# A change to a kernel

A Trainium2 kernel in raw Bass. Each change is traced through the code before it is run; then its result is given, and at the end why.

## The inputs

From the reference program:

~~~python
kernel_name = 'mk_metaformer_d4_conv_nhwc768_r4_90e6b5'
~~~

The reference program's inputs, by name, type and shape:

~~~text
x: float32 [1, 16, 16, 192]
L0_conv_wq: float32 [12, 16, 192]
L0_conv_bq: float32 [12, 16]
L0_conv_wk: float32 [12, 16, 192]
L0_conv_bk: float32 [12, 16]
L0_conv_wv: float32 [12, 16, 192]
L0_conv_bv: float32 [12, 16]
L0_conv_rel_pos_h: float32 [31, 16]
L0_conv_rel_pos_w: float32 [31, 16]
L0_conv_proj_w: float32 [192, 192]
L0_conv_proj_b: float32 [192]
L0_ffn_Wg: float32 [192, 8]
L0_ffn_W1: float32 [8, 192, 768]
L0_ffn_b1: float32 [8, 768]
L0_ffn_W2: float32 [8, 768, 192]
L0_ffn_b2: float32 [8, 192]
L1_conv_qkv_w: float32 [192, 576]
L1_conv_qkv_b: float32 [576]
L1_conv_proj_w: float32 [192, 192]
L1_conv_proj_b: float32 [192]
L1_conv_rel_pos_h: float32 [63, 16]
L1_conv_rel_pos_w: float32 [63, 16]
L1_ffn_Wr: float32 [192, 8]
L1_ffn_br: float32 [8]
L1_ffn_Wfc: float32 [8, 192, 768]
L1_ffn_bfc: float32 [8, 768]
L1_ffn_Wproj: float32 [8, 768, 192]
L1_ffn_bproj: float32 [8, 192]
L2_conv_qkv_w: float32 [192, 576]
L2_conv_qkv_b: float32 [576]
L2_conv_proj_w: float32 [192, 192]
L2_conv_proj_b: float32 [192]
L2_conv_rel_pos_h: float32 [63, 16]
L2_conv_rel_pos_w: float32 [63, 16]
L2_ffn_ln1_w: float32 [192]
L2_ffn_ln2_w: float32 [192]
L2_ffn_c_attn_w: float32 [576, 192]
L2_ffn_c_proj_w: float32 [192, 192]
L2_ffn_w_g: float32 [8, 192]
L2_ffn_c_fc: float32 [8, 192, 768]
L2_ffn_c_proj_e: float32 [8, 768, 192]
L3_conv_gate_w: float32 [8, 192]
L3_conv_w1: float32 [8, 768, 192]
L3_conv_b1: float32 [8, 768]
L3_conv_w2: float32 [8, 192, 768]
L3_conv_b2: float32 [8, 192]
L3_conv_ws1: float32 [768, 192]
L3_conv_bs1: float32 [768]
L3_conv_ws2: float32 [192, 768]
L3_conv_bs2: float32 [192]
L3_ffn_Wg_s: float32 [1, 192, 384]
L3_ffn_Wu_s: float32 [1, 192, 384]
L3_ffn_Wd_s: float32 [1, 384, 192]
L3_ffn_Wg_r: float32 [8, 192, 384]
L3_ffn_Wu_r: float32 [8, 192, 384]
L3_ffn_Wd_r: float32 [8, 384, 192]
L3_ffn_W_router: float32 [192, 8]
L3_ffn_expert_bias: float32 [8]
~~~

## The kernel

This version passes the check below. Parts that the changes do not touch are left out, as marked.

~~~python
from contextlib import ExitStack
import concourse.bass as bass
from concourse import mybir
F32 = mybir.dt.float32
U32 = mybir.dt.uint32
ALU = mybir.AluOpType
ACT = mybir.ActivationFunctionType
AX = mybir.AxisListType
P = 128
SIDE = 16
T = SIDE * SIDE
TT = T // P
C = 192
KC = 2
CH = C // KC
NH = 12
HD = C // NH
SLOT = 64
PAIRS = NH // 2
GROUPS = NH // 4
REL = 2 * SIDE - 1
RELS = 2 * REL
RELW = RELS * NH
RELH = RELW // KC
E = 8
HB = 3
CAP = 64
NEG = -3.0e38
CONST = {}
_at = 0
for _name, _n in (("ident", P), ("earlier", P), ("ones", P), ("iota", E), ("onehot", TT * 2 * SIDE), ("rowhot", TT * SIDE),
                  ("causal", TT * T)):
    CONST[_name] = slice(_at, _at + _n)
    _at += _n
CONST_W = _at
ATTN = (dict(rel=True, eps=1e-6), dict(rel=True, eps=1e-6), dict(rel=True, eps=1e-6), dict(rel=False, eps=1e-5))
MOE = (
    dict(n=8, act="relu", b=True, rbias=False, over_all=True, cap=False, eps=1e-5),
    dict(n=8, act="gelu_tanh", b=True, rbias=True, over_all=False, cap=False, eps=1e-5),
    dict(n=8, act="gelu", b=False, rbias=False, over_all=False, cap=True, eps=1e-5),
    dict(n=9, act="gelu", b=True, rbias=False, over_all=False, cap=False, eps=1e-6),
    dict(n=9, act="glu", b=False, rbias=True, over_all=False, cap=False, eps=1e-5),
)
BASE = [sum(m["n"] for m in MOE[:i]) for i in range(len(MOE) + 1)]
FUNC = {"relu": ACT.Relu, "gelu_tanh": ACT.Gelu_apprx_tanh, "gelu": ACT.Gelu, "glu": ACT.Silu}
BLOCKS = (("attn", 0), ("moe", 0), ("attn", 1), ("moe", 1), ("attn", 2), ("attn", 3), ("moe", 2), ("moe", 3), ("moe", 4))
def metaformer_kernel(nc, a, out):
    ctx = ExitStack()
    with ctx:
        def sb(name, shape, dt=F32):
            return ctx.enter_context(nc.sbuf_tensor(name, shape, dt))
        def sem(name):
            return ctx.enter_context(nc.semaphore(name))
# ... lines 54 to 61 left out
        xn = sb("xn", [P, TT, C])
        xT = sb("xT", [CH, KC, T])
        consts = sb("consts", [P, CONST_W])
        ident = consts[:, CONST["ident"]]
# ... lines 66 to 80 left out
        smask = sb("smask", [P, 2, TT, 2, T])
        nmax = sb("nmax", [P, 2, TT, 2])
        rsum = sb("rsum", [P, 2, TT, 2])
        rinv = sb("rinv", [P, 2, TT, 2])
        probs = sb("probs", [P, 2, TT, 2, T])
        pT = sb("pT", [P, 2, TT, 2, T])
        oT = sb("oT", [P, GROUPS, T])
        w1 = [sb(f"w1_{s}", [CH, KC * 768]) for s in range(2)]
        w2 = [sb(f"w2_{s}", [P, 2 * HB * C]) for s in range(2)]
        wr = sb("wr", [CH, 5, KC, E])
        rbias = sb("rbias", [P, 2, TT, E])
        b1 = sb("b1", [P, 3, 9 * 2 * HB])
        b2 = sb("b2", [9, 3, C])
        lnw = sb("lnw", [CH, 2, KC])
        hid = sb("hid", [P, 2 * HB, T])
# ... lines 96 to 101 left out
        expl = sb("expl", [P, TT, E])
        first = sb("first", [P, TT, E])
        sel = sb("sel", [P, TT, E])
        chosen = sb("chosen", [P, TT, E])
        den = sb("den", [P, TT])
        rden = sb("rden", [P, TT])
        valid = sb("valid", [P, TT, E])
        gates = sb("gates", [P, TT, E + 1])
        gT = sb("gT", [E + 1, T])
        scratch = nc.dram_tensor("rel_scratch", [3, T, RELW], F32, kind="Internal").ap()
        bank = [ctx.enter_context(nc.psum_tensor(f"bank{i}", [P, 512], F32)) for i in range(8)]
        B_QT0, B_QK, B_REL, B_V = 0, (1, 2), (3, 4, 5, 6), 7
        B_KT, B_QT = (0, 1, 2), (3, 4, 5)
        B_S, B_PT, B_O, B_PROJ = ((6, 7), (0, 1)), (2, 3), (4, 5, 4), 2
        B_H, B_Y, B_R, B_B2, B_LN = (0, 1, 2), (3, 4), 5, 6, 7
        x_in, c_in = sem("x_in"), sem("consts_in")
        aw_in = [sem(f"attn_weights_in{i}") for i in range(4)]
        mw_in = [sem(f"moe_small_in{i}") for i in range(5)]
        slot_in = [sem(f"expert_weights_in{s}") for s in range(2)]
        rel_out = [sem(f"rel_to_dram{t}") for t in range(TT)]
        rel_in = [sem(f"rel_from_dram{t}") for t in range(TT)]
        y_out = sem("result_out")
        dve_own, pool_own = sem("dve_own"), sem("pool_own")
        pool_ready = sem("pool_constants_ready")
        kst_ready = sem("k_onehots_ready")
# ... lines 127 to 139 left out
        proj_psum = sem("proj_psum")
        r_psum, negm_ready, expl_ready = sem("router_psum"), sem("neg_logit_max_ready"), sem("exp_logits_ready")
        sel_ready, pos_psum, gates_ready = sem("selection_ready"), sem("positions_psum"), sem("gates_ready")
        gT_psum, gT_ready, b2_psum = sem("gatesT_psum"), sem("gatesT_ready"), sem("b2_psum")
        h_psum, h_ready = sem("hidden_psum"), sem("hidden_ready")
        silu_ready, glu_ready = sem("silu_ready"), sem("glu_ready")
        y_psum, acc_done = sem("expert_out_psum"), sem("expert_out_added")
        def rel_ap(i, t, along):
            step_h, step_w = SIDE * RELW, RELW
            if along == 0:
                first_at, step_h = t * (SIDE // TT) * NH, step_h + NH
            else:
                first_at, step_w = REL * NH, step_w + NH
            return bass.AP(scratch.tensor, i * T * RELW + t * P * RELW + first_at,
                           [[step_h, SIDE // TT], [step_w, SIDE], [1, SIDE * NH]])
        def rel_keys_ap(kh):
            return bass.AP(scratch.tensor, kh * (RELW - NH) + (REL + SIDE - 1) * NH,
                           [[NH, SIDE], [SIDE * RELW, SIDE], [1, NH]])
        def rel_loads(n):
            return 16 * (1 + SIDE // TT) + 32 * n
        block = ctx.enter_context(nc.Block())
        @block.sync
        def _(sp):
            def load_expert(m, j, i):
                g = BASE[m] + i
                s = g % 2
                e = 2 * j + i
                if m or not isinstance(j, int) or j:
                    sp.wait_ge(y_psum, 2 * (2 * j + g - 1))
                n2 = a[f"M{m}_w2"].shape[2]
                sp.dma_start(w1[s][:, :], a[f"M{m}_w1"][bass.ds(e, 1)].rearrange("a p n -> (a p) n"))\
                    .then_inc(slot_in[s], 16)
                sp.dma_start(w2[s][:, 0:n2], a[f"M{m}_w2"][bass.ds(e, 1)].rearrange("a p n -> (a p) n"))\
                    .then_inc(slot_in[s], 16)
            def load_attn(i):
                sp.dma_start(wqkv[:, i], a[f"A{i}_wqkv"]).then_inc(aw_in[i], 16)
                sp.dma_start(wproj[:, i], a[f"A{i}_wproj"]).then_inc(aw_in[i], 16)
                if ATTN[i]["rel"]:
                    sp.dma_start(bq_col[:, i], a[f"A{i}_bq"]).then_inc(aw_in[i], 16)
                    sp.dma_start(reltab[:, i], a[f"A{i}_reltab"]).then_inc(aw_in[i], 16)
                    sp.dma_start(bqkv[:, i], a[f"A{i}_bqkv"].partition_broadcast(P)).then_inc(aw_in[i], 16)
                    sp.dma_start(bproj[:, i], a[f"A{i}_bproj"].partition_broadcast(P)).then_inc(aw_in[i], 16)
            def load_small(m):
                sp.dma_start(wr[:, m], a[f"M{m}_wr"]).then_inc(mw_in[m], 16)
                if MOE[m]["rbias"]:
                    for t in range(TT):
                        sp.dma_start(rbias[:, m // 4, t], a[f"M{m}_rbias"].partition_broadcast(P)).then_inc(mw_in[m], 16)
                if MOE[m]["b"]:
                    n = MOE[m]["n"]
                    k = (0, 1, None, 2)[m]
                    sp.dma_start(b1[:, k, 0:n * 2 * HB], a[f"M{m}_b1"]).then_inc(mw_in[m], 16)
                    sp.dma_start(b2[0:n, k], a[f"M{m}_b2"]).then_inc(mw_in[m], 16)
            sp.dma_start(x[:, :, :], a["x"].rearrange("(t p) c -> p t c", p=P)).then_inc(x_in, 16)
            sp.dma_start(consts[:, :], a["consts"]).then_inc(c_in, 16)
            load_attn(0)
            load_small(0)
            nrel = 0
            for kind, n in BLOCKS:
                if kind == "attn":
                    if n < 3:
                        for i in range(2):
                            load_expert(n, 0, i)
                        if n < 2:
                            load_attn(n + 1)
                            load_small(n + 1)
                        else:
                            load_attn(3)
                            for m in (2, 3, 4):
                                load_small(m)
                            sp.dma_start(lnw[:, :, :], a["lnw"]).then_inc(mw_in[2], 16)
                    if ATTN[n]["rel"]:
                        for t in range(TT):
                            sp.wait_ge(rel_dve, TT * n + t + 1)
                            sp.wait_ge(rel_act, TT * n + t + 1)
                            sp.dma_start(scratch[n, t * P:(t + 1) * P, :], relall[:, t].rearrange("p r n -> p (r n)"))\
                                .then_inc(rel_out[t], 16)
                        for t in range(TT):
                            sp.wait_ge(rel_out[t], 16 * (n + 1))
                            if n == 0 and t == 0:
                                sp.wait_ge(rel_out[1], 16)
                            for along in range(1 if n == 0 else 2):
                                sp.dma_start(rel[:, t, along].rearrange("p r n -> p (r n)"), rel_ap(n, t, along))\
                                    .then_inc(rel_in[t], 16)
                            for k in range(SIDE // TT if n == 0 else 0):
                                sp.dma_start(rel[k * SIDE:(k + 1) * SIDE, t, 1], rel_keys_ap(t * (SIDE // TT) + k))\
                                    .then_inc(rel_in[t], 16)
                else:
                    if n > 2:
                        for i in range(2):
                            load_expert(n, 0, i)
                    with sp.Fori(1, E // 2) as j:
                        for i in range(2):
                            load_expert(n, j, i)
                    if MOE[n]["n"] > E:
                        load_expert(n, E // 2, 0)
            sp.wait_ge(acc_done, 2 * BASE[-1])
            sp.dma_start(out.rearrange("(t p) c -> p t c", p=P), x[:, :, :]).then_inc(y_out, 16)
            sp.wait_ge(y_out, 16)
        @block.gpsimd
        def _(pool):
            own = [0]
            def then(ins):
                own[0] += 1
                ins.then_inc(pool_own, 1)
            def ln(n):
                pool.wait_ge(var_ready, n + 1)
                pool.tensor_tensor(rstd[:, :], var_eps[:, :], minus_half[:, :], ALU.pow).then_inc(rstd_ready, 1)
            pool.memset(minus_half[:, :], -0.5).then_inc(pool_own, 1)
            pool.wait_ge(pool_own, 1)
            ln(0)
            pool.memset(q_st[:, :, :, :], 0.0).then_inc(pool_ready, 1)
            pool.memset(k_st[:, :, :, :], 0.0).then_inc(pool_ready, 1)
            pool.memset(v_st[:, :, :, :], 0.0).then_inc(pool_ready, 1)
            pool.memset(kT[:, :, :, :], 0.0).then_inc(pool_ready, 1)
            pool.memset(gates[:, :, E:E + 1], 1.0).then_inc(pool_ready, 1)
            pool.wait_ge(c_in, 16)
            pool.wait_ge(pool_ready, 2)
            for t in range(TT):
                at = CONST["onehot"].start + t * 2 * SIDE
                oh = consts[:, at:at + SIDE].unsqueeze(1).broadcast_to([P, NH, SIDE])
                pool.tensor_copy(k_st[:, t, :, HD:HD + SIDE], oh).then_inc(kst_ready, 1)
                at = CONST["rowhot"].start + t * SIDE
                oh = consts[:, at:at + SIDE].unsqueeze(1).broadcast_to([P, NH, SIDE])
                pool.tensor_copy(q_st[:, t, :, HD + SIDE:HD + 2 * SIDE], oh).then_inc(kst_ready, 1)
            def attn(n):
                if n == 1:
                    pool.wait_ge(kT_psum, 3)
                    for t in range(TT):
                        at = CONST["onehot"].start + t * 2 * SIDE + SIDE
                        oh = consts[:, at:at + SIDE].unsqueeze(1).broadcast_to([P, NH, SIDE])
                        pool.tensor_copy(k_st[:, t, :, HD + SIDE:HD + 2 * SIDE], oh).then_inc(kst_ready, 1)
                if ATTN[n]["rel"]:
                    for t in range(TT):
                        pool.wait_ge(rel_in[t], rel_loads(n))
                        for along in range(2):
                            side = k_st if n == 0 and along else q_st
# ... lines 276 to 278 left out
                else:
                    pool.wait_ge(qT_psum, 3 * n)
                    pool.memset(q_st[:, :, :, HD:HD + 2 * SIDE], 0.0).then_inc(q_rel_ready, 1)
                for p in range(PAIRS):
                    g = n * PAIRS + p
                    pool.wait_ge(rinv_ready, g + 1)
                    for t in range(TT):
                        pr = probs[:, p % 2, t]
# ... lines 287 to 295 left out
                        ln(nln)
                        nln += 1
                    attn(n)
                else:
                    ln(nln)
                    nln += 1
        @block.scalar
        def _(act):
            def x_transposed(k, weight):
                act.wait_ge(xT_psum, k + 1)
                if weight is None:
                    act.activation(xT[:, :, :].rearrange("p k t -> p (k t)"), bank[B_LN][0:CH, :], ACT.Copy).then_inc(xT_ready, 1)
                else:
                    act.wait_ge(mw_in[2], 32)
                    act.activation(xT[:, 0], bank[B_LN][0:CH, 0:T], ACT.Copy, scale=lnw[:, weight, 0:1])
                    act.activation(xT[:, 1], bank[B_LN][0:CH, T:2 * T], ACT.Copy, scale=lnw[:, weight, 1:2]).then_inc(xT_ready, 1)
            def attn(n):
                if ATTN[n]["rel"]:
                    for t in range(TT):
                        act.wait_ge(rel_psum, 4 * n + 2 * t + 2)
                        act.activation(relall[:, t, :, NH // 2:NH],
                                       bank[B_REL[2 * t + 1]][:, 0:RELH].rearrange("p (r n) -> p r n", n=NH // 2),
                                       ACT.Copy).then_inc(rel_act, 1)
                if n == 0:
                    act.wait_ge(pool_ready, 4)
                for b in range(3):
                    act.wait_ge(kT_psum, 3 * n + b + 1)
                    act.activation(kT[0:SLOT, 2 * b:2 * b + 2, 0, :],
                                   bank[B_KT[b]][0:SLOT, :].rearrange("p (a t) -> p a t", a=2), ACT.Copy).then_inc(kT_act, 1)
                for b in (0, 2):
                    act.wait_ge(qT_psum, 3 * n + b + 1)
                    act.activation(qT[:, 2 * b:2 * b + 2, :].rearrange("p a t -> p (a t)"), bank[B_QT[b]][:, :], ACT.Copy).then_inc(qT_act, 1)
                def exps(p):
                    for t in range(TT):
                        act.wait_ge(nmax_ready, 2 * (n * PAIRS + p) + t + 1)
                        for h in range(2):
                            src = smask[:, p % 2, t, h] if n == 3 else bank[B_S[p % 2][t]][:, h * T:(h + 1) * T]
                            act.activation(probs[:, p % 2, t, h], src, ACT.Exp, bias=nmax[:, p % 2, t, h:h + 1],
                                           accum_out=rsum[:, p % 2, t, h:h + 1]).then_inc(exp_ready, 1)
                exps(0)
                exps(1)
                for p in range(PAIRS):
                    act.wait_ge(pT_psum, n * PAIRS + p + 1)
                    act.activation(pT[:, p % 2, 0].rearrange("p h t -> p (h t)"), bank[B_PT[0]][:, :], ACT.Copy).then_inc(pT_act, 1)
                    if p + 2 < PAIRS:
                        exps(p + 2)
                    if p % 2:
                        g = p // 2
                        act.wait_ge(o_psum, n * PAIRS + p + 1)
                        act.activation(oT[:, g, :], bank[B_O[g]][:, 0:T], ACT.Copy).then_inc(o_ready, 1)
            def moe(m):
                cfg = MOE[m]
                act.wait_ge(negm_ready, m + 1)
                for t in range(TT):
                    act.activation(expl[:, t, :], logits[:, t, :], ACT.Exp, bias=nmax_l[:, t:t + 1]).then_inc(expl_ready, 1)
                if cfg["b"]:
                    act.wait_ge(mw_in[m], {0: 48, 1: 80, 3: 48}[m])
                def expert(j, i):
                    g = BASE[m] + i
                    for b in range(HB):
                        act.wait_ge(h_psum, 3 * (2 * j + g) + b + 1)
                        if cfg["act"] == "glu":
                            act.activation(silu_g[:, b, :], bank[B_H[b]][:, 0:T], ACT.Silu).then_inc(silu_ready, 1)
                        elif not cfg["b"]:
                            act.activation(hid[:, 2 * b:2 * b + 2, :].rearrange("p c t -> p (c t)"), bank[B_H[b]][:, :],
                                           FUNC[cfg["act"]]).then_inc(h_ready, 1)
                        else:
                            k = (0, 1, None, 2)[m]
                            for c in range(2):
                                at = (2 * j + i) * 2 * HB + 2 * b + c
                                ins = act.activation(hid[:, 2 * b + c, :], bank[B_H[b]][:, c * T:(c + 1) * T],
                                                     FUNC[cfg["act"]], bias=b1[:, k, bass.ds(at, 1)])
                            ins.then_inc(h_ready, 1)
                for i in range(2):
                    expert(0, i)
                    if cfg["b"] and i == 0:
                        k = (0, 1, None, 2)[m]
                        act.wait_ge(gT_psum, (k + 1))
                        act.activation(gT[0:cfg["n"], :], bank[B_R][0:cfg["n"], T:2 * T], ACT.Copy).then_inc(gT_ready, 1)
                with act.Fori(1, E // 2) as j:
                    for i in range(2):
                        expert(j, i)
                if cfg["n"] > E:
                    expert(E // 2, 0)
# ... lines 380 to 385 left out
        def _(pe):
            def x_transposed(k, n):
                if k == 0:
                    pe.wait_ge(c_in, 16)
                for t in range(TT):
                    pe.wait_ge(xn_ready, 2 * n + t + 1)
                    for c in range(KC):
                        ins = pe.transpose(bank[B_LN][0:CH, c * T + t * P:c * T + (t + 1) * P],
                                           xn[:, t, c * CH:(c + 1) * CH], ident)
                ins.then_inc(xT_psum, 1)
            def attn(n, k):
                pe.wait_ge(aw_in[n], 96 if ATTN[n]["rel"] else 32)
                pe.wait_ge(xT_ready, k + 1)
                if ATTN[n]["rel"]:
# ... lines 400 to 441 left out
                def scores(p):
# ... lines 443 to 452 left out
                    for t in range(TT):
                        pe.matmul(bank[B_S[p % 2][t]][:, :], qT[:, p, t * P:(t + 1) * P],
                                  kT[:, p].rearrange("p h t -> p (h t)"), start=True, stop=True).then_inc(s_psum, 1)
                scores(0)
                scores(1)
# ... lines 458 to 483 left out
                    pe.wait_ge(o_ready, GROUPS * n + g + 1)
                for t in range(TT):
                    for g in range(GROUPS):
                        ins = pe.matmul(bank[B_PROJ][:, t * C:(t + 1) * C], oT[:, g, t * P:(t + 1) * P], wproj[:, n, g, :],
                                        start=(g == 0), stop=(g == GROUPS - 1))
                ins.then_inc(proj_psum, 1)
            def moe(m, k):
                cfg = MOE[m]
                pe.wait_ge(mw_in[m], {0: 48, 1: 80, 2: 32, 3: 48, 4: 48}[m])
                pe.wait_ge(xT_ready, k + 1)
                for t in range(TT):
                    for c in range(KC):
                        ins = pe.matmul(bank[B_R][:, t * E:(t + 1) * E], xT[:, c, t * P:(t + 1) * P], wr[:, m, c, :],
                                        start=(c == 0), stop=(c == KC - 1))
                ins.then_inc(r_psum, 1)
                def expert(j, i):
                    g = BASE[m] + i
                    s = g % 2
                    glu = cfg["act"] == "glu"
                    pe.wait_ge(slot_in[s], 32 * (j + g // 2 + 1))
                    for b in range(HB):
                        for c2 in range(2):
                            at = (2 * b + c2) * P
                            for c in range(KC):
                                ins = pe.matmul(bank[B_H[b]][:, c2 * T:(c2 + 1) * T], w1[s][:, c * 768 + at:c * 768 + at + P],
                                                xT[:, c, :], start=(c == 0), stop=(c == KC - 1))
                        ins.then_inc(h_psum, 1)
                    pe.wait_ge(acc_done, 2 * (2 * j + g))
                    nc2 = HB if glu else 2 * HB
                    for t in range(TT):
                        for c in range(nc2):
                            if t == 0 and glu:
                                pe.wait_ge(glu_ready, 3 * (2 * j + g - BASE[4]) + c + 1)
                            if t == 0 and not glu and c % 2 == 0:
                                pe.wait_ge(h_ready, 3 * (2 * j + g) + c // 2 + 1)
                            ins = pe.matmul(bank[B_Y[t]][:, 0:C], hid[:, c, t * P:(t + 1) * P], w2[s][:, c * C:(c + 1) * C],
                                            start=(c == 0), stop=(c == nc2 - 1))
                        ins.then_inc(y_psum, 1)
                for i in range(2):
                    expert(0, i)
                    if i == 0 and cfg["cap"]:
                        pe.wait_ge(sel_ready, 1)
                        earlier, ones = consts[:, CONST["earlier"]], consts[:, CONST["ones"]]
                        pe.matmul(bank[B_R][:, 64:64 + E], earlier, sel[:, 0, :], start=True, stop=True)
                        pe.matmul(bank[B_R][:, 64 + E:64 + 2 * E], ones, sel[:, 0, :], start=True, stop=False)
                        pe.matmul(bank[B_R][:, 64 + E:64 + 2 * E], earlier, sel[:, 1, :], start=False, stop=True)\
                            .then_inc(pos_psum, 1)
                    if cfg["b"]:
                        kb = (0, 1, None, 2)[m]
                        n = cfg["n"]
                        if i == 0:
                            pe.wait_ge(gates_ready, m + 1)
                            for t in range(TT):
                                ins = pe.transpose(bank[B_R][0:n, T + t * P:T + (t + 1) * P], gates[:, t, 0:n], ident)
                            ins.then_inc(gT_psum, 1)
                        else:
                            pe.wait_ge(gT_ready, kb + 1)
                            for t in range(TT):
                                ins = pe.matmul(bank[B_B2][:, t * C:(t + 1) * C], gT[0:n, t * P:(t + 1) * P], b2[0:n, kb, :],
                                                start=True, stop=True)
                            ins.then_inc(b2_psum, 1)
                with pe.Fori(1, E // 2) as j:
                    for i in range(2):
                        expert(j, i)
                if cfg["n"] > E:
                    expert(E // 2, 0)
# ... lines 550 to 557 left out
        def _(dve):
            own = [0]
            def then(ins):
                own[0] += 1
                ins.then_inc(dve_own, 1)
            def settle():
                dve.wait_ge(dve_own, own[0])
            def ln(n, src, eps, dst=xn):
                for t in range(TT):
                    then(dve.bn_stats(stats[:, t, :], src[:, t, :]))
                settle()
                for t in range(TT):
                    then(dve.bn_aggr(moments[:, t, :], stats[:, t, :]))
                settle()
                dve.tensor_scalar(var_eps[:, :], moments[:, :, 1], eps, None, ALU.add).then_inc(var_ready, 1)
                dve.wait_ge(rstd_ready, n + 1)
                for t in range(TT):
                    dve.tensor_scalar(dst[:, t, :], src[:, t, :], moments[:, t, 0:1], rstd[:, t:t + 1],
                                      ALU.subtract, ALU.mult).then_inc(xn_ready, 1)
            def attn(n):
# ... lines 578 to 625 left out
                def row_max(p):
                    for t in range(TT):
                        dve.wait_ge(s_psum, 2 * (n * PAIRS + p) + t + 1)
                        s = bank[B_S[p % 2][t]][:, :].rearrange("p (h k) -> p h k", h=2)
                        if n == 3:
                            at = CONST["causal"].start + t * T
                            mask = consts[:, at:at + T].unsqueeze(1).broadcast_to([P, 2, T])
                            then(dve.tensor_tensor(smask[:, p % 2, t], s, mask, ALU.add))
                            settle()
                            s = smask[:, p % 2, t]
                        dve.tensor_reduce(nmax[:, p % 2, t, :], s, AX.X, ALU.max, negate=True).then_inc(nmax_ready, 1)
                def recip(p):
                    dve.wait_ge(exp_ready, 4 * (n * PAIRS + p + 1))
                    dve.reciprocal(rinv[:, p % 2].rearrange("p t h -> p (t h)"), rsum[:, p % 2].rearrange("p t h -> p (t h)"))\
                        .then_inc(rinv_ready, 1)
# ... lines 641 to 643 left out
                for p in range(PAIRS):
                    if p + 1 < PAIRS:
                        recip(p + 1)
                    dve.wait_ge(pT_psum, n * PAIRS + p + 1)
                    dve.tensor_copy(pT[:, p % 2, 1].rearrange("p h t -> p (h t)"), bank[B_PT[1]][:, :]).then_inc(pT_dve, 1)
                    if p + 2 < PAIRS:
                        row_max(p + 2)
# ... lines 651 to 656 left out
            def moe(m):
# ... lines 658 to 669 left out
                settle()
                dve.tensor_scalar(nmax_l[:, :], top8[:, :, 0], -1.0, None, ALU.mult).then_inc(negm_ready, 1)
                for t in range(TT):
                    then(dve.max_index(top_i[:, t, :], top8[:, t, :], logits[:, t, :]))
# ... lines 674 to 679 left out
                for t in range(TT):
                    ins = dve.scalar_tensor_tensor(sel[:, t, :], iota, top_f[:, t, 1:2], first[:, t, :], ALU.is_equal, ALU.add)
                    if cfg["cap"] and t:
                        ins.then_inc(sel_ready, 1)
                    else:
                        then(ins)
                settle()
                if cfg["cap"]:
                    dve.wait_ge(sel_ready, 1)
                dve.wait_ge(expl_ready, 2 * (m + 1))
                then(dve.tensor_tensor(chosen[:, :, :], expl[:, :, :], sel[:, :, :], ALU.mult))
                settle()
                then(dve.tensor_reduce(den[:, :], (expl if cfg["over_all"] else chosen)[:, :, :], AX.X, ALU.add))
                settle()
                then(dve.reciprocal(rden[:, :], den[:, :]))
                settle()
                if cfg["cap"]:
                    dve.wait_ge(pos_psum, 1)
                    then(dve.tensor_scalar(valid[:, :, :], bank[B_R][:, 64:64 + TT * E].rearrange("p (t e) -> p t e", t=TT),
                                           float(CAP), None, ALU.is_lt))
                    settle()
                    then(dve.tensor_tensor(chosen[:, :, :], chosen[:, :, :], valid[:, :, :], ALU.mult))
                    settle()
                for t in range(TT):
                    ins = dve.tensor_scalar(gates[:, t, 0:E], chosen[:, t, :], rden[:, t:t + 1], None, ALU.mult)
                    if t == 0:
                        then(ins)
                ins.then_inc(gates_ready, 1)
                settle()
                dve.wait_ge(gates_ready, m + 1)
                def expert(j, i):
                    g = BASE[m] + i
                    if cfg["act"] == "glu":
                        for b in range(HB):
                            dve.wait_ge(silu_ready, 3 * (2 * j + i) + b + 1)
                            dve.tensor_tensor(hid[:, b, :], silu_g[:, b, :], bank[B_H[b]][:, T:2 * T], ALU.mult)\
                                .then_inc(glu_ready, 1)
                    for t in range(TT):
                        dve.wait_ge(y_psum, 2 * (2 * j + g) + t + 1)
                        dve.scalar_tensor_tensor(x[:, t, :], bank[B_Y[t]][:, 0:C], gates[:, t, bass.ds(2 * j + i, 1)],
                                                 x[:, t, :], ALU.mult, ALU.add).then_inc(acc_done, 1)
                if m == 2:
                    then(dve.tensor_tensor(x[:, :, :], x[:, :, :], tln[:, :, :], ALU.add))
                    settle()
                for i in range(2):
                    expert(0, i)
                if cfg["b"]:
                    k = (0, 1, None, 2)[m]
                    dve.wait_ge(b2_psum, k + 1)
                    dve.wait_ge(acc_done, 2 * (BASE[m] + 2))
                    then(dve.tensor_tensor(x[:, :, :], bank[B_B2][:, 0:TT * C].rearrange("p (t c) -> p t c", t=TT), x[:, :, :], ALU.add))
                    settle()
# ... lines 732 to 734 left out
                if cfg["n"] > E:
                    expert(E // 2, 0)
                dve.wait_ge(acc_done, 2 * BASE[m + 1])
            dve.wait_ge(x_in, 16)
            nln = 0
# ... lines 740 to 751 left out
def _layout(i):
    import numpy as np
    def rows(w):
        return np.ascontiguousarray(w.reshape(KC, CH, -1).transpose(1, 0, 2))
    def heads_padded(w):
        p = np.zeros((GROUPS, 4, 32, w.shape[1]), w.dtype)
        p[:, :, :HD] = w.reshape(GROUPS, 4, HD, -1)
        return np.ascontiguousarray(p.reshape(GROUPS, P, -1).transpose(1, 0, 2))
    def rel_table(th, tw, n):
        t = np.zeros((NH // KC, HD, RELS, NH // KC), th.dtype)
        tw = tw[:REL]
        both = np.concatenate([th[:REL], tw if n else tw[::-1]], 0).T
        for h in range(NH // KC):
            t[h, :, :, h] = both
        return np.ascontiguousarray(t.reshape(CH, RELH))
    def up(w):
        return np.ascontiguousarray(w.reshape(w.shape[0], KC, CH, -1).transpose(0, 2, 1, 3).reshape(w.shape[0], CH, -1))
    def down(w):
        n = w.shape[0]
        return np.ascontiguousarray(w.reshape(n, -1, P, C).transpose(0, 2, 1, 3).reshape(n, P, -1))
    def cols(b):
        return np.ascontiguousarray(b.reshape(b.shape[0], -1, P).transpose(2, 0, 1).reshape(P, -1))
# ... lines 774 to 786 left out
    w1 = [i["L0_ffn_W1"], i["L1_ffn_Wfc"], i["L2_ffn_c_fc"],
          np.concatenate([i["L3_conv_w1"], i["L3_conv_ws1"][None]], 0).transpose(0, 2, 1)]
    w2 = [i["L0_ffn_W2"], i["L1_ffn_Wproj"], i["L2_ffn_c_proj_e"],
          np.concatenate([i["L3_conv_w2"], i["L3_conv_ws2"][None]], 0).transpose(0, 2, 1)]
# ... lines 791 to 801 left out
    a["lnw"] = np.ascontiguousarray(np.stack([i["L2_ffn_ln1_w"], i["L2_ffn_ln2_w"]], 0).reshape(2, KC, CH).transpose(2, 0, 1))
    c = np.zeros((P, CONST_W), np.float32)
    c[:, CONST["ident"]] = np.eye(P)
    c[:, CONST["earlier"]] = np.triu(np.ones((P, P)), 1)
    c[:, CONST["ones"]] = 1.0
    c[:, CONST["iota"]] = np.arange(E)
    tok = np.arange(T)
    hot = np.zeros((T, 2, SIDE), np.float32)
    hot[tok, 0, SIDE - 1 - tok // SIDE] = 1.0
    hot[tok, 1, SIDE - 1 - tok % SIDE] = 1.0
    c[:, CONST["onehot"]] = hot.reshape(TT, P, 2 * SIDE).transpose(1, 0, 2).reshape(P, -1)
    row = (tok[:, None] // SIDE == np.arange(SIDE)).astype(np.float32)
    c[:, CONST["rowhot"]] = row.reshape(TT, P, SIDE).transpose(1, 0, 2).reshape(P, -1)
# ... lines 815 to 818 left out
def kernel(**inputs):
# ... lines 820 to 825 left out
    for name, v in _layout({k: _np.asarray(v) for k, v in inputs.items()}).items():
        v = _np.ascontiguousarray(v)
        arrays[f"in_{name}_dram"] = v
        args[name] = nc.dram_tensor(f"in_{name}_dram", v.shape, _mybir.dt.from_np(v.dtype), kind="ExternalInput").ap()
    out = nc.dram_tensor("out_dram", (T, C), F32, kind="ExternalOutput").ap()
# ... lines 831 to 834 left out
~~~

## The check

Each version is built for the chip and then run in the instruction-level simulator with its race detector on. The run must end, and the outputs must be finite and agree with the reference within bounds. A version can fail by a data race, a semaphore race, a deadlock, NaN or inf, wrong values, a read of memory that it has not written, or a refusal by the build. The simulator fills memory that was never written with NaN and refuses most reads of bytes that still belong to an earlier tile.

## Change 1, to the kernel above

~~~diff
--- before.py
+++ after.py
@@ -28,7 +28,7 @@
 NEG = -3.0e38
 CONST = {}
 _at = 0
-for _name, _n in (("ident", P), ("earlier", P), ("ones", P), ("iota", E), ("onehot", TT * 2 * SIDE), ("rowhot", TT * SIDE),
+for _name, _n in (("ident", P), ("earlier", P), ("ones", P), ("iota", E), ("onehot", TT * 2 * SIDE), ("rowhot", TT * SIDE), ("places", 64),
                   ("causal", TT * T)):
     CONST[_name] = slice(_at, _at + _n)
     _at += _n
@@ -41,7 +41,10 @@
     dict(n=9, act="gelu", b=True, rbias=False, over_all=False, cap=False, eps=1e-6),
     dict(n=9, act="glu", b=False, rbias=True, over_all=False, cap=False, eps=1e-5),
 )
-BASE = [sum(m["n"] for m in MOE[:i]) for i in range(len(MOE) + 1)]
+BASE = [sum(m["n"] for m in MOE[:i] if not m["cap"]) for i in range(len(MOE) + 1)]
+EP = E // 2
+SHIFT = (0, 0, 0, 0, 1)
+USED = ((0, 0), (4, 4), (8, 8), (10, 10), (15, 14))
 FUNC = {"relu": ACT.Relu, "gelu_tanh": ACT.Gelu_apprx_tanh, "gelu": ACT.Gelu, "glu": ACT.Silu}
 BLOCKS = (("attn", 0), ("moe", 0), ("attn", 1), ("moe", 1), ("attn", 2), ("attn", 3), ("moe", 2), ("moe", 3), ("moe", 4))
 def metaformer_kernel(nc, a, out):
@@ -85,8 +88,8 @@
         probs = sb("probs", [P, 2, TT, 2, T])
         pT = sb("pT", [P, 2, TT, 2, T])
         oT = sb("oT", [P, GROUPS, T])
-        w1 = [sb(f"w1_{s}", [CH, KC * 768]) for s in range(2)]
-        w2 = [sb(f"w2_{s}", [P, 2 * HB * C]) for s in range(2)]
+        w1 = [sb(f"w1_{s}", [CH, KC * 768]) for s in range(4)]
+        w2 = [sb(f"w2_{s}", [P, 2 * HB * C]) for s in range(4)]
         wr = sb("wr", [CH, 5, KC, E])
         rbias = sb("rbias", [P, 2, TT, E])
         b1 = sb("b1", [P, 3, 9 * 2 * HB])
@@ -105,19 +108,27 @@
         chosen = sb("chosen", [P, TT, E])
         den = sb("den", [P, TT])
         rden = sb("rden", [P, TT])
-        valid = sb("valid", [P, TT, E])
+        place = sb("place", [P, TT, E])
         gates = sb("gates", [P, TT, E + 1])
         gT = sb("gT", [E + 1, T])
+        disp = probs[:, 0].rearrange("p t h k -> p t (h k)")
+        comb = probs[:, 1].rearrange("p t h k -> p t (h k)")
+        combT = pT[:, 0].rearrange("p t h k -> p (t h) k")
+        xdT = pT[0:CH, 1].rearrange("p t h k -> p t (h k)")
+        hplace = smask[:, 0].rearrange("p t h k -> p (t h k)")[:, 0:768]
+        hplaceT = hid[:, 0:HB, :].rearrange("p c t -> p (c t)")
+        yplace = smask[:, 1].rearrange("p t h k -> p (t h k)")[:, 0:C]
         scratch = nc.dram_tensor("rel_scratch", [3, T, RELW], F32, kind="Internal").ap()
         bank = [ctx.enter_context(nc.psum_tensor(f"bank{i}", [P, 512], F32)) for i in range(8)]
         B_QT0, B_QK, B_REL, B_V = 0, (1, 2), (3, 4, 5, 6), 7
         B_KT, B_QT = (0, 1, 2), (3, 4, 5)
         B_S, B_PT, B_O, B_PROJ = ((6, 7), (0, 1)), (2, 3), (4, 5, 4), 2
         B_H, B_Y, B_R, B_B2, B_LN = (0, 1, 2), (3, 4), 5, 6, 7
+        B_XD, B_HP, B_HT, B_YP, B_SUM = (0, 1), ((0, 1), (2, 3)), (5, 6), 7, 4
         x_in, c_in = sem("x_in"), sem("consts_in")
         aw_in = [sem(f"attn_weights_in{i}") for i in range(4)]
         mw_in = [sem(f"moe_small_in{i}") for i in range(5)]
-        slot_in = [sem(f"expert_weights_in{s}") for s in range(2)]
+        slot_in = [sem(f"expert_weights_in{s}") for s in range(4)]
         rel_out = [sem(f"rel_to_dram{t}") for t in range(TT)]
         rel_in = [sem(f"rel_from_dram{t}") for t in range(TT)]
         y_out = sem("result_out")
@@ -143,6 +154,12 @@
         gT_psum, gT_ready, b2_psum = sem("gatesT_psum"), sem("gatesT_ready"), sem("b2_psum")
         h_psum, h_ready = sem("hidden_psum"), sem("hidden_ready")
         silu_ready, glu_ready = sem("silu_ready"), sem("glu_ready")
+        disp_ready, comb_ready = sem("dispatch_ready"), sem("combine_ready")
+        xd_psum, xd_act, xd_dve = sem("dispatched_psum"), sem("dispatched_act"), sem("dispatched_dve")
+        combT_psum, combT_act, combT_dve = sem("combT_psum"), sem("combT_act"), sem("combT_dve")
+        hp_psum, hp_ready = sem("pair_hidden_psum"), sem("pair_hidden_ready")
+        hpT_psum, hpT_act, hpT_dve = sem("pair_hiddenT_psum"), sem("pair_hiddenT_act"), sem("pair_hiddenT_dve")
+        yp_psum, yp_ready, sum_psum = sem("pair_out_psum"), sem("pair_out_ready"), sem("sum_psum")
         y_psum, acc_done = sem("expert_out_psum"), sem("expert_out_added")
         def rel_ap(i, t, along):
             step_h, step_w = SIDE * RELW, RELW
@@ -161,11 +178,19 @@
         @block.sync
         def _(sp):
             def load_expert(m, j, i):
-                g = BASE[m] + i
-                s = g % 2
                 e = 2 * j + i
-                if m or not isinstance(j, int) or j:
-                    sp.wait_ge(y_psum, 2 * (2 * j + g - 1))
+                s = (i + SHIFT[m]) % 2
+                first = isinstance(j, int) and j == 0
+                if m == 2:
+                    s = e % 4
+                    if e < 2:
+                        sp.wait_ge(y_psum, 2 * (BASE[m] + i - 1))
+                    elif e >= 4:
+                        sp.wait_ge(yp_psum, e // 2 - 1)
+                elif m == 3 and first:
+                    sp.wait_ge(yp_psum, 3)
+                elif m or not first:
+                    sp.wait_ge(y_psum, 2 * (2 * j + BASE[m] + i - 1))
                 n2 = a[f"M{m}_w2"].shape[2]
                 sp.dma_start(w1[s][:, :], a[f"M{m}_w1"][bass.ds(e, 1)].rearrange("a p n -> (a p) n"))\
                     .then_inc(slot_in[s], 16)
@@ -197,6 +222,9 @@
             for kind, n in BLOCKS:
                 if kind == "attn":
                     if n < 3:
+                        if n == 2:
+                            load_expert(2, 1, 0)
+                            load_expert(2, 1, 1)
                         for i in range(2):
                             load_expert(n, 0, i)
                         if n < 2:
@@ -227,6 +255,10 @@
                     if n > 2:
                         for i in range(2):
                             load_expert(n, 0, i)
+                    if n == 2:
+                        for e in range(4, E):
+                            load_expert(n, e // 2, e % 2)
+                        continue
                     with sp.Fori(1, E // 2) as j:
                         for i in range(2):
                             load_expert(n, j, i)
@@ -299,6 +331,14 @@
                 else:
                     ln(nln)
                     nln += 1
+                    if n == 2:
+                        pool.wait_ge(gates_ready, n + 1)
+                        for t in range(TT):
+                            pool.wait_ge(disp_ready, t + 1)
+                            pool.tensor_tensor(comb[:, t].rearrange("p (e c) -> p e c", e=E),
+                                               disp[:, t].rearrange("p (e c) -> p e c", e=E),
+                                               gates[:, t, 0:E].unsqueeze(2).broadcast_to([P, E, CAP]), ALU.mult)\
+                                .then_inc(comb_ready, 1)
         @block.scalar
         def _(act):
             def x_transposed(k, weight):
@@ -343,6 +383,22 @@
                         g = p // 2
                         act.wait_ge(o_psum, n * PAIRS + p + 1)
                         act.activation(oT[:, g, :], bank[B_O[g]][:, 0:T], ACT.Copy).then_inc(o_ready, 1)
+            def places():
+                act.wait_ge(xd_psum, 1)
+                act.activation(xdT[:, 0], bank[B_XD[0]][0:CH, :], ACT.Copy, scale=lnw[:, 1, 0:1]).then_inc(xd_act, 1)
+                def gelu(ep):
+                    for b in range(2):
+                        act.wait_ge(hp_psum, 2 * ep + b + 1)
+                        act.activation(hplace[:, b * 384:(b + 1) * 384], bank[B_HP[ep % 2][b]][:, 0:384], ACT.Gelu)\
+                            .then_inc(hp_ready, 1)
+                gelu(0)
+                act.wait_ge(combT_psum, 2)
+                act.activation(combT[:, 2:4, :].rearrange("p a t -> p (a t)"), bank[B_HT[1]][:, :], ACT.Copy).then_inc(combT_act, 1)
+                for ep in range(EP):
+                    act.wait_ge(hpT_psum, 2 * ep + 1)
+                    act.activation(hplaceT[:, 0:384], bank[B_HT[0]][:, 0:384], ACT.Copy).then_inc(hpT_act, 1)
+                    if ep + 1 < EP:
+                        gelu(ep + 1)
             def moe(m):
                 cfg = MOE[m]
                 act.wait_ge(negm_ready, m + 1)
@@ -366,6 +422,8 @@
                                 ins = act.activation(hid[:, 2 * b + c, :], bank[B_H[b]][:, c * T:(c + 1) * T],
                                                      FUNC[cfg["act"]], bias=b1[:, k, bass.ds(at, 1)])
                             ins.then_inc(h_ready, 1)
+                if cfg["cap"]:
+                    return places()
                 for i in range(2):
                     expert(0, i)
                     if cfg["b"] and i == 0:
@@ -487,6 +545,81 @@
                         ins = pe.matmul(bank[B_PROJ][:, t * C:(t + 1) * C], oT[:, g, t * P:(t + 1) * P], wproj[:, n, g, :],
                                         start=(g == 0), stop=(g == GROUPS - 1))
                 ins.then_inc(proj_psum, 1)
+            def places():
+                pe.wait_ge(sel_ready, 1)
+                earlier, ones = consts[:, CONST["earlier"]], consts[:, CONST["ones"]]
+                pe.matmul(bank[B_R][:, 64:64 + E], earlier, sel[:, 0, :], start=True, stop=True)
+                pe.matmul(bank[B_R][:, 64 + E:64 + 2 * E], ones, sel[:, 0, :], start=True, stop=False)
+                pe.matmul(bank[B_R][:, 64 + E:64 + 2 * E], earlier, sel[:, 1, :], start=False, stop=True)\
+                    .then_inc(pos_psum, 1)
+                for t in range(TT):
+                    pe.wait_ge(disp_ready, t + 1)
+                    for c in range(KC):
+                        ins = pe.matmul(bank[B_XD[c]][0:CH, :], xn[:, t, c * CH:(c + 1) * CH], disp[:, t],
+                                        start=(t == 0), stop=(t == TT - 1))
+                ins.then_inc(xd_psum, 1)
+                def up(ep):
+                    for ab in range(2):
+                        s = (2 * ep + ab) % 4
+                        pe.wait_ge(slot_in[s], 32 * ((USED[2][s] if s < 2 else 0) + ep // 2 + 1))
+                    for b in range(2):
+                        for c in range(KC):
+                            for ab in range(2):
+                                e = 2 * ep + ab
+                                ins = pe.matmul(bank[B_HP[ep % 2][b]][ab * CAP:(ab + 1) * CAP, 0:384],
+                                                xdT[:, c, e * CAP:(e + 1) * CAP],
+                                                w1[e % 4][:, c * 768 + b * 384:c * 768 + (b + 1) * 384],
+                                                start=(c == 0), stop=(c == KC - 1))
+                        ins.then_inc(hp_psum, 1)
+                def add(ep):
+                    pe.wait_ge(yp_ready, ep + 1)
+                    if ep == 0:
+                        pe.wait_ge(combT_act, 1)
+                        pe.wait_ge(combT_dve, 1)
+                    for t in range(TT):
+                        ins = pe.matmul(bank[B_SUM][:, t * C:(t + 1) * C], combT[:, ep, t * P:(t + 1) * P], yplace,
+                                        start=(ep == 0 and t == 0), stop=(ep == EP - 1), skip_group_check=True)
+                    if ep == EP - 1:
+                        ins.then_inc(sum_psum, 1)
+                pe.wait_ge(xd_act, 1)
+                pe.wait_ge(xd_dve, 1)
+                up(0)
+                for t in range(TT):
+                    pe.wait_ge(comb_ready, t + 1)
+                for b in range(2):
+                    for p in range(2):
+                        for t in range(TT):
+                            ep = 2 * b + p
+                            ins = pe.transpose(bank[B_HT[b]][:, p * T + t * P:p * T + (t + 1) * P],
+                                               comb[:, t, ep * P:(ep + 1) * P], ident)
+                    ins.then_inc(combT_psum, 1)
+                for ep in range(EP):
+                    if ep + 1 < EP:
+                        up(ep + 1)
+                    for b in range(2):
+                        pe.wait_ge(hp_ready, 2 * ep + b + 1)
+                        if ep == 0 and b == 0:
+                            pe.wait_ge(combT_dve, 1)
+                        if ep == 0 and b == 1:
+                            pe.wait_ge(combT_act, 1)
+                        for c in range(HB):
+                            ins = pe.transpose(bank[B_HT[b]][:, c * P:(c + 1) * P],
+                                               hplace[:, (b * HB + c) * P:(b * HB + c + 1) * P], ident)
+                        ins.then_inc(hpT_psum, 1)
+                    if ep:
+                        add(ep - 1)
+                    for c in range(2 * HB):
+                        if c == 0:
+                            pe.wait_ge(hpT_act, ep + 1)
+                        if c == HB:
+                            pe.wait_ge(hpT_dve, ep + 1)
+                        for ab in range(2):
+                            ins = pe.matmul(bank[B_YP][ab * CAP:(ab + 1) * CAP, 0:C],
+                                            hplaceT[:, c * P + ab * CAP:c * P + (ab + 1) * CAP],
+                                            w2[(2 * ep + ab) % 4][:, c * C:(c + 1) * C],
+                                            start=(c == 0), stop=(c == 2 * HB - 1))
+                    ins.then_inc(yp_psum, 1)
+                add(EP - 1)
             def moe(m, k):
                 cfg = MOE[m]
                 pe.wait_ge(mw_in[m], {0: 48, 1: 80, 2: 32, 3: 48, 4: 48}[m])
@@ -498,9 +631,9 @@
                 ins.then_inc(r_psum, 1)
                 def expert(j, i):
                     g = BASE[m] + i
-                    s = g % 2
+                    s = (i + SHIFT[m]) % 2
                     glu = cfg["act"] == "glu"
-                    pe.wait_ge(slot_in[s], 32 * (j + g // 2 + 1))
+                    pe.wait_ge(slot_in[s], 32 * (j + USED[m][s] + 1))
                     for b in range(HB):
                         for c2 in range(2):
                             at = (2 * b + c2) * P
@@ -519,15 +652,10 @@
                             ins = pe.matmul(bank[B_Y[t]][:, 0:C], hid[:, c, t * P:(t + 1) * P], w2[s][:, c * C:(c + 1) * C],
                                             start=(c == 0), stop=(c == nc2 - 1))
                         ins.then_inc(y_psum, 1)
+                if cfg["cap"]:
+                    return places()
                 for i in range(2):
                     expert(0, i)
-                    if i == 0 and cfg["cap"]:
-                        pe.wait_ge(sel_ready, 1)
-                        earlier, ones = consts[:, CONST["earlier"]], consts[:, CONST["ones"]]
-                        pe.matmul(bank[B_R][:, 64:64 + E], earlier, sel[:, 0, :], start=True, stop=True)
-                        pe.matmul(bank[B_R][:, 64 + E:64 + 2 * E], ones, sel[:, 0, :], start=True, stop=False)
-                        pe.matmul(bank[B_R][:, 64 + E:64 + 2 * E], earlier, sel[:, 1, :], start=False, stop=True)\
-                            .then_inc(pos_psum, 1)
                     if cfg["b"]:
                         kb = (0, 1, None, 2)[m]
                         n = cfg["n"]
@@ -686,6 +814,16 @@
                 settle()
                 if cfg["cap"]:
                     dve.wait_ge(sel_ready, 1)
+                if cfg["cap"]:
+                    dve.wait_ge(pos_psum, 1)
+                    then(dve.scalar_tensor_tensor(place[:, :, :], bank[B_R][:, 64:64 + TT * E].rearrange("p (t e) -> p t e", t=TT),
+                                                  1.0, sel[:, :, :], ALU.add, ALU.mult))
+                    settle()
+                    for t in range(TT):
+                        dve.tensor_tensor(disp[:, t].rearrange("p (e c) -> p e c", e=E),
+                                          consts[:, CONST["places"]].unsqueeze(1).broadcast_to([P, E, CAP]),
+                                          place[:, t, :].unsqueeze(2).broadcast_to([P, E, CAP]), ALU.is_equal)\
+                            .then_inc(disp_ready, 1)
                 dve.wait_ge(expl_ready, 2 * (m + 1))
                 then(dve.tensor_tensor(chosen[:, :, :], expl[:, :, :], sel[:, :, :], ALU.mult))
                 settle()
@@ -693,13 +831,6 @@
                 settle()
                 then(dve.reciprocal(rden[:, :], den[:, :]))
                 settle()
-                if cfg["cap"]:
-                    dve.wait_ge(pos_psum, 1)
-                    then(dve.tensor_scalar(valid[:, :, :], bank[B_R][:, 64:64 + TT * E].rearrange("p (t e) -> p t e", t=TT),
-                                           float(CAP), None, ALU.is_lt))
-                    settle()
-                    then(dve.tensor_tensor(chosen[:, :, :], chosen[:, :, :], valid[:, :, :], ALU.mult))
-                    settle()
                 for t in range(TT):
                     ins = dve.tensor_scalar(gates[:, t, 0:E], chosen[:, t, :], rden[:, t:t + 1], None, ALU.mult)
                     if t == 0:
@@ -718,9 +849,22 @@
                         dve.wait_ge(y_psum, 2 * (2 * j + g) + t + 1)
                         dve.scalar_tensor_tensor(x[:, t, :], bank[B_Y[t]][:, 0:C], gates[:, t, bass.ds(2 * j + i, 1)],
                                                  x[:, t, :], ALU.mult, ALU.add).then_inc(acc_done, 1)
-                if m == 2:
+                if cfg["cap"]:
                     then(dve.tensor_tensor(x[:, :, :], x[:, :, :], tln[:, :, :], ALU.add))
+                    dve.wait_ge(xd_psum, 1)
+                    dve.tensor_scalar(xdT[:, 1], bank[B_XD[1]][0:CH, :], lnw[:, 1, 1:2], None, ALU.mult).then_inc(xd_dve, 1)
+                    dve.wait_ge(combT_psum, 1)
+                    dve.tensor_copy(combT[:, 0:2, :].rearrange("p a t -> p (a t)"), bank[B_HT[0]][:, :]).then_inc(combT_dve, 1)
+                    for ep in range(EP):
+                        dve.wait_ge(hpT_psum, 2 * ep + 2)
+                        dve.tensor_copy(hplaceT[:, 384:768], bank[B_HT[1]][:, 0:384]).then_inc(hpT_dve, 1)
+                        dve.wait_ge(yp_psum, ep + 1)
+                        dve.tensor_copy(yplace, bank[B_YP][:, 0:C]).then_inc(yp_ready, 1)
+                    dve.wait_ge(sum_psum, 1)
                     settle()
+                    then(dve.tensor_tensor(x[:, :, :], bank[B_SUM][:, 0:TT * C].rearrange("p (t c) -> p t c", t=TT), x[:, :, :], ALU.add))
+                    settle()
+                    return
                 for i in range(2):
                     expert(0, i)
                 if cfg["b"]:
@@ -805,6 +949,7 @@
     c[:, CONST["earlier"]] = np.triu(np.ones((P, P)), 1)
     c[:, CONST["ones"]] = 1.0
     c[:, CONST["iota"]] = np.arange(E)
+    c[:, CONST["places"]] = np.arange(1, CAP + 1)
     tok = np.arange(T)
     hot = np.zeros((T, 2, SIDE), np.float32)
     hot[tok, 0, SIDE - 1 - tok // SIDE] = 1.0
~~~

### Trace

1. The diff, hunk by hunk.
 - `CONST` gains `places` (64 columns). `BASE` skips the cap block, giving [0, 8, 16, 16, 25, 34]. `EP`=4, `SHIFT` and `USED` are new.
 - `w1`, `w2` and `slot_in` go from 2 to 4.
 - `place` replaces `valid`. Views: `disp`, `comb` on `probs`; `combT`, `xdT` on `pT`; `hplace`, `yplace` on `smask`; `hplaceT` on `hid`.
 - Bank names: XD (0,1), HP ((0,1),(2,3)), HT (5,6), YP 7, SUM 4. About sixteen semaphores are added.
 - SP: slot arithmetic, `yp_psum` waits, static loads for block 2. Pool: `comb`.
 - ACT and PE: `places()`. DVE: `place`, `disp`, a capacity tail; the `valid` code goes. `_layout` fills `places` with 1..64.

2. Space. Growth is 2·6144 + 2·4608 + 256 = 21760 bytes per partition. Declarations are partly left out, so no total can be formed; the printed buffers are mostly 8 KiB or less, far from the trn2 limit.

3. Slot counts. Blocks 0 and 1 use each of slots 0 and 1 eight times, matching `USED[2]`=(8,8). In block 2, e%4 gives slots 0,1 at e=0,1 and again at e=4,5: ten, matching `USED[3]`. Slots 2,3 start at 0. `up(0)` waits 32·9, `up(2)` 32·10, `up(1)` 32·1, `up(3)` 32·2. Block 3 has nine experts: 15 and 14, and `SHIFT[4]`=1 starts block 4 on slot 1. The counts agree.

4. Are weights overwritten early? e=4,5 wait `yp_psum` 1, after pair 0's second matmuls; e=6,7 wait 2; block 3's first two wait 3, after pair 2, the last user of slots 0,1. Block 3 at j=1, i=0 waits `y_psum` 2·(2+16−1)=34, its expert 0. Block 4's first waits 48, block 3's expert 7 on slot 1; its second waits 50, expert 8 on slot 0. All close.

5. Dispatch arithmetic. `place` is (position+1)·sel; equality with 1..64 drops zeros and values above 64, so capacity survives. The instruction has one PSUM input (bank 5) and one SBUF input, legal for VectorE, and `settle()` precedes the `disp` reads. `disp` overwrites `probs[:, 0]`, whose last reader, PE's pair-4 transposes of attention 3, DVE passed through `pT_psum`. Pool writes `probs[:, 1]` only after `gates_ready`, later on that DVE chain, and touches no PSUM.

6. Accumulation. In `up`, two groups are open in one bank, on partitions 0-63 and 64-127. The Trainium skill's PSUM page says `first_mm` clears the bank only in the quadrants written, so these are independent. In `add`, only ep=0, t=0 starts; it clears the bank's bits, so t=1's first write overwrites and later ones add. `bank[B_SUM]` 0:384 fits.

7. Layout. `w1` columns c·768+b·384 are hidden units; `hplace` rows are ab·64+place; transposed chunk c pairs with `w2` chunk c. `combT` index 2b+p equals the pair. Values look right. `lnw` on DVE comes after `xd_psum`, which follows PE's wait `mw_in[2]` 32, and wr plus lnw make exactly 32.

8. PSUM reuse. `up(0)` overwrites banks 0,1 after `xd_act` and `xd_dve`. `up(2)` reuses 0,1 after PE waited `hp_ready` 1 and 2 at ep=0. `up(3)` reuses 2,3 after `hp_ready` 3 and 4. Banks 5,6 are rewritten at ep+1 after `hpT_act` and `hpT_dve` of ep, and first after `combT_dve`, `combT_act`. Bank 7 at ep+1 follows `add(ep)`, which waits `yp_ready`. These close.

9. SBUF reuse on the tail. `hplaceT` is rewritten for ep+1 after `hpT_psum` 2ep+3 (ACT) or 2ep+4 (DVE), signalled after PE's matmuls of ep. `yplace` for ep+1 follows `yp_psum` ep+2, after `add(ep)`. Both close.

10. `hplace` has one copy. Is its rewrite ordered after the transposes that read it? PE at ep=0 issues `up(1)`, incrementing `hp_psum` to 3 and 4, then transposes `hplace[:, 0:384]` (`hpT_psum` 1), then `hplace[:, 384:768]` (`hpT_psum` 2). ACT waits `act.wait_ge(hpT_psum, 2 * ep + 1)`, value 1, copies bank 5, and calls `gelu(1)`. Its b=0 write to columns 0:384 is covered by `hpT_psum` 1. Its b=1 write to columns 384:768 waits only `hp_psum` 4, an increment PE made before either group of transposes.

11. Could another wait close it? The b=1 transposes wait `hp_ready` 2, which orders them after `gelu(0)`, and `combT_act` 1, which ACT posted before its `hpT_psum` wait. Both run from ACT to PE, the wrong direction. `hpT_psum` 2 is awaited by DVE alone, and ACT waits on nothing DVE posts in `gelu`. ACT's next wait is `hpT_psum` 3, after `gelu(1)` ends. Nothing orders PE's read of columns 384:768 before ACT's write.

12. Middle and last trips. At ep=1, `up(2)` posts `hp_psum` 5 and 6 before the transposes; ACT waits `hpT_psum` 3 and `hp_psum` 6, while the reads finish at 4. At ep=2 ACT waits 5 against reads finishing at 6. At ep=3 no `gelu` follows. The gap occurs three times. PE and ACT are independent engines, so the likely lag of a copy and one gelu is timing, not an ordering.

13. Is there a hang? PE's chain of disp, xd, `up(0)`, comb, transposes needs ACT's exponentials, issued before `places()`, and Pool's `comb`, needing `gates_ready`, which DVE posts before `xd_psum`. No cycle. DVE's early `return` skips `acc_done`, consistent with the new `BASE`.

14. Forecast: arithmetic, slots, PSUM banks and progress hold in the printed lines. The one fault is the unordered write of `hplace[:, 384:768]` by ACT against PE's second transposes, missing on every schedule though the accesses may lie apart in time. The race detector should report it first, before any wrong value appears.

Verdict before the run: it fails with a data race (chance of passing: 7 in 100).

### Result

The version failed with a data race.

~~~text
RaceCondition: Single-core race (core 0)
WRITE(smask) without proper synchronization with prior op READ(smask) which is PE instruction #979, but this WRITE is only synchronized with PE instructions through #978.
Prior Instruction I-2420 :  PE Matmult wait:S[combT_act]>=1 out=[dt.float32@bank6_set:[[512, 128], [1, 128]]] in=[dt.float32@consts_set:[[1064, 128], [1, 128]], dt.float32@smask_set+384:[[2048, 128], [1, 128]]] start_tensor_calc=True stop_tensor_calc=True is_transpose=True tile_size=(128, 128) tile_position=(0, 0) 
Current Instruction I-1071 : ACT Activation wait:S[pair_hidden_psum]>=4 out=[dt.float32@smask_set+384:[[2048, 128], [1, 384]]] in=[dt.float32@bank3_set:[[512, 128], [1, 384]], 0, 1, 0] func=ActivationFunctionType.Gelu  update:S[pair_hidden_ready]++1
~~~

## Trying a fix

Steps 10 to 12 found this. READ is PE #979, the `ident` transpose of `smask_set+384` into bank 6; ACT's Gelu, ordered only through #978, writes those columns after `pair_hidden_psum` 4. The `b=1` write needs `hpT_psum` at `2 * ep`; its single-copy siblings close.

~~~diff
--- before.py
+++ after.py
@@ -390,4 +390,6 @@
                     for b in range(2):
                         act.wait_ge(hp_psum, 2 * ep + b + 1)
+                        if ep and b:
+                            act.wait_ge(hpT_psum, 2 * ep)
                         act.activation(hplace[:, b * 384:(b + 1) * 384], bank[B_HP[ep % 2][b]][:, 0:384], ACT.Gelu)\
                             .then_inc(hp_ready, 1)
~~~

For `gelu(1)` to `gelu(3)` the second write now waits for counts 2, 4 and 6, posted by the last transpose of the previous pair. PE posts each after `up(ep)` and needs only the previous pair's `hp_ready` counts, so no cycle arises. No memory or semaphore is added. The remaining risk is a value error or second race that the detector's early stop hid, some of it in left-out lines; the printed counts close, so a pass is likely. Chance of passing: 88 in 100.

The patched version passed the check.

The pass confirms the order for the simulator; the patched version was not run on a chip. The patch cures the fault and adds no more order than the reads need, giving up ACT's freedom to write the second half during those transposes. The forecast's "needs only the previous pair's `hp_ready` counts" is false: PE also waits `slot_in` for `up(ep)`, `combT_act` and `combT_dve` at ep=0, and earlier pairs' `hpT_act`, `hpT_dve` and `yp_ready`. ACT posts its share before the new wait, so no cycle follows.

## Why change 1 failed

The rule, from the code and the message: columns of a single-buffered tile that one engine reads and another engine writes may be rewritten only after a wait that covers their last reader. Before the change, `h_psum` covered it: PE finished an expert's reads of `hid` before the next expert's first matmuls. Issuing `up(ep + 1)` ahead of the transposes took that cover from `hp_psum`.

On a chip, the Trainium skill's architecture page calls unsynchronised access by parallel engines a real hazard. ACT's bank 5 copy and one gelu come first, so overlap is unlikely; not run.

The trace in hindsight. The forecast was right, and for the reported cause. Steps 10 and 11 decided it, and step 12's recount holds: gaps at `gelu(1)`, `gelu(2)` and `gelu(3)`, with 1, 3, 5 awaited and 2, 4, 6 needed.

Step 5's last reader of `probs` rested on left-out lines, and step 2 formed no total because of them. The pass of the patched version settles, for the simulator only, the doubts over slot counts, bank reuse, weight loads and progress. The runs showed no second fault.

To carry over. When a change passes a single-buffered tile between engines in two halves, check for each half that some wait, direct or through another engine, orders the rewrite after that half's own last read; a count posted after the first half's reads but before the second's does not cover the second.
